# A change to a kernel

A Trainium2 kernel in Tile. Each change is traced through the code before it is run; then its result is given, and at the end why.

## The reference

~~~python
import numpy as np
import jax
import jax.numpy as jnp
def _softmax(x, axis=-1):
    return jax.nn.softmax(x, axis=axis)
def _gelu(x):
    return jax.nn.gelu(x, approximate=True)
def _silu(x):
    return jax.nn.silu(x)
def _sigmoid(x):
    return jax.nn.sigmoid(x)
def _layernorm(x, axis=-1, eps=1e-05):
    m = jnp.mean(x, axis=axis, keepdims=True)
    v = jnp.var(x, axis=axis, keepdims=True)
    return (x - m) / jnp.sqrt(v + eps)
def _scatter_add(tgt, idx, src, axis=0):
    return tgt.at[idx].add(src)
def _segment_sum(src, seg, n):
    return jax.ops.segment_sum(src, seg, n)
kernel_name = 'mk_recurrent_d1_jaxref_r8_4b7ec9'
def setup_inputs(seed: int=0):
    np.random.seed(seed)
    _w = jnp.asarray
    def _L0_attn_setup():
        import jax, jax.numpy as jnp
        import numpy as np
        import math
        B, L, D, H = (32, 64, 512, 32)
        HD = D // H
        key = jax.random.key(seed)
        ks = jax.random.split(key, 9)
        s = 1.0 / math.sqrt(D)
        return {'x': jax.random.normal(ks[0], (B, L, D), jnp.float32), 'Wq': jax.random.normal(ks[1], (D, D), jnp.float32) * s, 'bq': jax.random.normal(ks[2], (D,), jnp.float32) * s, 'Wk': jax.random.normal(ks[3], (D, D), jnp.float32) * s, 'bk': jax.random.normal(ks[4], (D,), jnp.float32) * s, 'Wv': jax.random.normal(ks[5], (D, D), jnp.float32) * s, 'bv': jax.random.normal(ks[6], (D,), jnp.float32) * s, 'Wo': jax.random.normal(ks[7], (D, D), jnp.float32) * s, 'bo': jax.random.normal(ks[8], (D,), jnp.float32) * s}
    _L0_attn_in = _L0_attn_setup()
    def _L0_ffn_setup():
        import jax, jax.numpy as jnp
        import numpy as np
        BATCH, TOK, DIM, OUT = (4, 256, 512, 512)
        E, R, TOP_K = (8, 16, 2)
        SCALING = 16.0 / R
        key = jax.random.key(seed)
        ks = jax.random.split(key, 6)
        return {'x': jax.random.normal(ks[0], (BATCH, TOK, DIM), dtype=jnp.float32), 'W_base': jax.random.normal(ks[1], (OUT, DIM), dtype=jnp.float32) / np.sqrt(DIM), 'b_base': jax.random.normal(ks[2], (OUT,), dtype=jnp.float32) * 0.01, 'W_gate': jax.random.normal(ks[3], (E, DIM), dtype=jnp.float32) * 0.01, 'A': jax.random.normal(ks[4], (E, R, DIM), dtype=jnp.float32) / np.sqrt(DIM), 'B': jax.random.normal(ks[5], (OUT, OUT // OUT * R * 0 + R), dtype=jnp.float32)[None].repeat(E, 0) * 0.0 + jax.random.normal(ks[5], (E, OUT, R), dtype=jnp.float32) * 0.02}
    _L0_ffn_in = _L0_ffn_setup()
    _d = {'L0_attn_x': _L0_attn_in['x'], 'L0_attn_Wq': _L0_attn_in['Wq'], 'L0_attn_bq': _L0_attn_in['bq'], 'L0_attn_Wk': _L0_attn_in['Wk'], 'L0_attn_bk': _L0_attn_in['bk'], 'L0_attn_Wv': _L0_attn_in['Wv'], 'L0_attn_bv': _L0_attn_in['bv'], 'L0_attn_Wo': _L0_attn_in['Wo'], 'L0_attn_bo': _L0_attn_in['bo'], 'L0_ffn_W_base': _L0_ffn_in['W_base'], 'L0_ffn_b_base': _L0_ffn_in['b_base'], 'L0_ffn_W_gate': _L0_ffn_in['W_gate'], 'L0_ffn_A': _L0_ffn_in['A'], 'L0_ffn_B': _L0_ffn_in['B']}
    _x0 = _d['L0_attn_x']
    _d['L0_attn_x'] = jax.random.normal(jax.random.fold_in(jax.random.key(seed), 1), (2, 1024, 512), dtype=_x0.dtype)
    del _x0
    return _d
def reference(L0_attn_x, L0_attn_Wq, L0_attn_bq, L0_attn_Wk, L0_attn_bk, L0_attn_Wv, L0_attn_bv, L0_attn_Wo, L0_attn_bo, L0_ffn_W_base, L0_ffn_b_base, L0_ffn_W_gate, L0_ffn_A, L0_ffn_B):
    def _L0_attn_ref(x, Wq, bq, Wk, bk, Wv, bv, Wo, bo):
        import jax, jax.numpy as jnp
        import numpy as np
        import math
        B, L, D, H = (32, 64, 512, 32)
        HD = D // H
        b, l, d = x.shape
        h, hd = (H, HD)
        q = (x @ Wq.T + bq).reshape(b, l, h, hd).transpose(0, 2, 1, 3)
        k = (x @ Wk.T + bk).reshape(b, l, h, hd).transpose(0, 2, 1, 3)
        v = (x @ Wv.T + bv).reshape(b, l, h, hd).transpose(0, 2, 1, 3)
        scores = jnp.einsum('bhqd,bhkd->bhqk', q, k) / math.sqrt(hd)
        causal = jnp.tril(jnp.ones((l, l), bool))
        scores = jnp.where(causal, scores, -jnp.inf)
        att = jax.nn.softmax(scores, axis=-1)
        out = jnp.einsum('bhqk,bhkd->bhqd', att, v)
        out = out.transpose(0, 2, 1, 3).reshape(b, l, d)
        return out @ Wo.T + bo
    def _L0_ffn_ref(x, W_base, b_base, W_gate, A, B):
        import jax, jax.numpy as jnp
        import numpy as np
        BATCH, TOK, DIM, OUT = (4, 256, 512, 512)
        E, R, TOP_K = (8, 16, 2)
        SCALING = 16.0 / R
        result = jnp.einsum('bnd,od->bno', x, W_base) + b_base
        logits = jnp.einsum('bnd,ed->bne', x, W_gate)
        probs = jax.nn.softmax(logits.astype(jnp.float32), axis=-1)
        top_p, top_i = jax.lax.top_k(probs, TOP_K)
        top_p = top_p / jnp.sum(top_p, axis=-1, keepdims=True)
        top_p = top_p.astype(x.dtype)
        route_w = jnp.sum(jax.nn.one_hot(top_i, E, dtype=x.dtype) * top_p[..., None], axis=-2)
        h = jnp.einsum('bnd,erd->bner', x, A)
        hw = h * route_w[..., None]
        delta = jnp.einsum('bner,eor->bno', hw, B)
        return result + delta * SCALING
    x = L0_attn_x
    xn = _layernorm(x, axis=-1)
    s = _L0_attn_ref(xn, L0_attn_Wq, L0_attn_bq, L0_attn_Wk, L0_attn_bk, L0_attn_Wv, L0_attn_bv, L0_attn_Wo, L0_attn_bo)
    g = _silu(_L0_ffn_ref(xn, L0_ffn_W_base, L0_ffn_b_base, L0_ffn_W_gate, L0_ffn_A, L0_ffn_B))
    x = x + s * g
    return x
~~~

## The kernel

This version passes the check below. Parts that the changes do not touch are left out, as marked.

~~~python
from contextlib import ExitStack
import concourse.bass as bass
import concourse.tile as tile
from concourse import mybir
from concourse.masks import make_identity
from concourse._compat import with_exitstack
F32 = mybir.dt.float32
F32R = mybir.dt.float32r
BF16 = mybir.dt.bfloat16
I32 = mybir.dt.int32
AF = mybir.ActivationFunctionType
ALU = mybir.AluOpType
# ... lines 13 to 15 left out
P = 128
D = 512
H = 32
HD = 16
HP = 32
VS = HD + 1
VW = H * VS + HP - VS
NG = H // 4
KC = D // P
E = 8
R = 16
ER = E * R
LN_EPS = 1e-5
NEG = -3.0e38
NF = 2 + 4 * 2 * 4
# ... lines 31 to 38 stand in the diff
            for a in (*args, *named.values()):
                if hasattr(a, "shape"):
                    n = 1
# ... lines 42 to 48 stand in the diff
def attn_gated_block(ctx: ExitStack, tc: tile.TileContext, *args):
# ... lines 50 to 57 left out
            general(general_ctx, tc, *args)
# ... lines 59 to 64 stand in the diff
    TT = C // P
    ctx.enter_context(tc.manual_schedule(engines=ENGINES))
    cst = ctx.enter_context(tc.tile_pool(name="cst", bufs=1))
    sb = ctx.enter_context(tc.tile_pool(name="sb", bufs=2))
    small = ctx.enter_context(tc.tile_pool(name="small", bufs=3))
    ps_s = ctx.enter_context(tc.tile_pool(name="ps_s", bufs=2, space=PSUM))
    dram = ctx.enter_context(tc.tile_pool(name="dram", bufs=2, space=bass.MemoryType.DRAM))
    ps_mm = ctx.enter_context(tc.tile_pool(name="ps_mm", bufs=2, space=PSUM))
    ps_av = ctx.enter_context(tc.tile_pool(name="ps_av", bufs=2, space=PSUM))
    def chunk_tile(b, c):
        return sb.tile([P, TT, D], F32, tag="x", bufs=1, name=f"x_{b}_{c}")
# ... lines 76 to 87 left out
    def pair_up(t):
# ... lines 89 to 95 stand in the diff
    def load_whole(src, name):
        t = sb.tile([P, KC, D], F32, tag="xnT", bufs=3, name=name)
# ... lines 98 to 103 left out
    b_rows = sb.tile([2 * KC, P], F32, tag="hl", bufs=1, name="b_rows")
    nc.scalar.dma_start(out=b_rows[0:KC], in_=bq.rearrange("(kc p) -> kc p", p=P))
    nc.scalar.dma_start(out=b_rows[KC : 2 * KC], in_=bk.rearrange("(kc p) -> kc p", p=P))
    wqks = [load_qk(0)]
# ... lines 108 to 132 left out
    b_sb = cst.tile([P, 2 * KC], F32, name="b_sb")
    bq_sb, bk_sb = b_sb[:, 0:KC], b_sb[:, KC : 2 * KC]
    b_less = cst.tile([P, KC], F32, name="b_less")
    b_pair = cst.tile([P, 2 * KC], F32, name="b_pair")
# ... lines 137 to 140 left out
    for par in range(2):
        ve.tensor_reduce(
            half[:, par : par + 1],
            ident.rearrange("p (s a d) -> p a s d", a=2, d=HD)[:, par],
# ... lines 145 to 156 stand in the diff
        allow_small_or_imprecise_dtypes=True,
    )
    ones = cst.tile([P, 1], F32, name="ones")
    nc.gpsimd.memset(ones, 1.0)
    W = C // HD
    dens = cst.tile([P, NB * KC * NC - 1, W], F32, name="dens")
    rc_last = cst.tile([P, 2, TT, 4], F32, name="rc_last")
    MM = 0.853
    WAIT = object()
    PAUSE = object()
    turned_at, now = {}, [0]
    xns, xnTs, kTs, qTs, vs, gs, oTs, kfs = {}, {}, {}, {}, {}, {}, {}, []
# ... lines 169 to 199 left out
    SQ = 32
    NS = P // SQ
    def layernorm_task(b, c):
# ... lines 203 to 212 left out
        for _ in range(3 if b else 2):
# ... lines 214 to 220 left out
        xnT = sb.tile([P, KC, C], F32, tag="xnT", bufs=3, name=f"xnT_{b}_{c}")
        for k0 in range(0, KC, 2):
            sq = sb.tile([P, 2, NS, TT, SQ], F32, tag="sq", bufs=1, name="sq")
            for t in range(TT):
                yield PAUSE
                ve.transpose(
                    out=sq[:, :, :, t],
                    in_=tiles[t][:, k0 * P : (k0 + 2) * P].rearrange(
                        "p (k q d) -> p k q d", k=2, q=NS
# ... lines 230 to 239 stand in the diff
                        out=xnT[q * SQ : (q + 1) * SQ, k0 : k0 + 2].rearrange(
                            "d k (i m) -> d k i m", i=NS
# ... lines 242 to 252 stand in the diff
        kT = sb.tile([P, C], F32, tag="kf", bufs=2, name="kf_0_0_0")
        xnTs[0, 0], qTs[0, 0, 0] = xnT, qT
        kfs.append(kT)
        pq = ps_av.tile([P, C], F32, tag="av", name="pq_first")
        pk = ps_av.tile([P, C], F32, tag="av", name="pk_first")
        def turn(t):
            pt = mm_tile("pt_x")
            for k in range(KC):
# ... lines 261 to 267 stand in the diff
        def project_first(ps, w, t):
            cols = slice(t * P, (t + 1) * P)
# ... lines 270 to 273 left out
        def queries(par):
            ve.tensor_scalar(
                qT[:, par], pq, bq_sb[:, 0:1], half[:, par : par + 1], ALU.add, ALU.mult
# ... lines 277 to 283 stand in the diff
        s0 = yield from statistics(first[0 : 1])
        s1 = yield from statistics(first[1 : 2])
# ... lines 286 to 292 stand in the diff
        s3 = yield from statistics(first[3 : 4])
        transform(2, s2)
        project_first(pk, wqks[0][:, 3 * KC :], 0)
# ... lines 296 to 310 left out
        kTs[0, 0, 0] = sb.tile([P, 2, C], F32R, tag="kT", bufs=4, name="kT_0_0_0")
        low = sb.tile([P, C], F32, tag="rb", bufs=1, name="low_0_0_0")
        def apart():
            ve.stream_shuffle(low, kT, PAIRED)
# ... lines 315 to 326 stand in the diff
                pq, lhsT=wqks[oc][:, k, :], rhs=xnT[:, k, :], start=k == 0, stop=k == KC - 1
# ... lines 328 to 380 stand in the diff
            matmul(
                ps,
                lhsT=xnT[:, k, t * P : (t + 1) * P],
# ... lines 384 to 397 left out
    def v_task(b, i):
        if not first_v:
            first_v.append(value_tile(b, 0))
        pv = mm_tile("pv")
        for _ in project(pv, b, i, wv_sb):
            yield MM
        ve.tensor_add(
            heads(first_v[0])[:, i, :, 0:HD],
            pv.rearrange("p (h r) -> p h r", h=H),
            bv_sb.rearrange("p (h r) -> p h r", h=H),
        )
        vs[b, i] = first_v[0][:, i]
        yield MM
    BK = C // 2
# ... lines 412 to 442 left out
    def combine_task(name, given=None):
        src, bias = weights[name]
        w = given or load_whole(src, f"w_{name}")
        for _ in range(0 if given else 3):
            yield WAIT
        at = {
            (i, j): w[:, 2 * i : 2 * i + 2, BK * j : BK * j + BK]
            for i in range(2) for j in range(2)
# ... lines 451 to 458 stand in the diff
    def issue_parts():
# ... lines 460 to 475 left out
    def qk_weights_task(n):
        oc = n % KC
# ... lines 478 to 480 left out
        else:
            if n >= 2:
# ... lines 483 to 486 left out
                yield WAIT
            w = wqks[n]
            yield from four_sums(
                {(i, j): w[:, 4 * j + 2 * i : 4 * j + 2 * i + 2] for i in range(2) for j in range(2)},
# ... lines 491 to 496 stand in the diff
        qk_ready[n] = now[0] + (2 if n >= KC else 0)
        yield WAIT
# ... lines 499 to 508 left out
        def place(n):
            s[n] = sb.tile([P, 2, BK], F32, tag=f"sum{n}", bufs=1, name=f"asum{n}")
            return s[n]
# ... lines 512 to 528 left out
    def block_task(k, slot, final, more=None):
        name, b, c = stages[k]
        at = tokens(k)
        bias = weights[name][1]
# ... lines 533 to 603 left out
    def qk_blocks_task(k):
# ... lines 605 to 611 stand in the diff
        place = {"11": 0, "21": 2, "12": 4, "22": 6, "t1": 8, "t2": 10, "t3": 12, "t4": 14}
        def product(name, a):
            ps = mm_tile(name)[:, 0:BK]
            n = place[PARTS[made[k]]]
# ... lines 616 to 619 left out
        def add(o, ps, t, more=0.0):
# ... lines 621 to 632 left out
        add(keys[0], p5, keys[0])
        add(keys[1], p5, q[1])
        yield MM
# ... lines 636 to 642 stand in the diff
    def values_task(k):
        _, b, c = stages[k]
# ... lines 645 to 650 left out
    def block_of(t):
# ... lines 652 to 658 stand in the diff
                matmul(
                    ps[:, t * BK : t * BK + BK],
                    lhsT=hwTs[b, c][:, :, 2 * i + t],
                    rhs=wB_sb[:, BK * j : BK * j + BK],
# ... lines 663 to 665 left out
        def final(i, j):
            for x in [x for x in later if x[1].__name__ == "multiply"]:
# ... lines 668 to 686 stand in the diff
        def load():
# ... lines 688 to 695 stand in the diff
                if len(xts) < 4:
                    load()
            later.append((now[0] + 1, store))
# ... lines 699 to 701 left out
    g_tiles = {}
    def routed_task(b, c):
        hl = hls.pop((b, c))
# ... lines 705 to 709 left out
        def over(t):
            return t.unsqueeze(2).to_broadcast([P, TT, E])
        mx = each("mx")
        ve.tensor_reduce(mx, lg, AX.X, ALU.max)
# ... lines 714 to 720 stand in the diff
            key = every(f"key{n}")
            ve.tensor_tensor(key, p, over(m), ALU.is_equal)
            ve.tensor_tensor(
                key, key, rev.unsqueeze(1).to_broadcast([P, TT, E]), ALU.mult
# ... lines 725 to 747 left out
        sq = sb.tile([P, NS, TT, SQ], F32, tag="sq", bufs=1, name="hsq")
        ve.transpose(
# ... lines 750 to 769 stand in the diff
        hl = sb.tile([P, TT, ER + E], F32, tag="hl", bufs=1, name="hl")
        for t in range(TT):
# ... lines 772 to 778 stand in the diff
    def outputs(b, c):
        if (b, c) not in oTs:
            oTs[b, c] = sb.tile([P, KC, C], F32, tag="oT", name=f"oT_{b}_{c}")
        return oTs[b, c]
    def post(n, b, oc, c, avs):
# ... lines 784 to 788 left out
        back = dram.tile([2, 4, C], F32, tag="back", name="back")
        def leave():
            for par, t in enumerate((o, avs)):
                nc.sync.dma_start(
                    out=den[par].rearrange("s j w -> s (j w)"), in_=t[HD - par :: HP]
# ... lines 794 to 805 stand in the diff
            for par in range(2):
                nc.sync.dma_start(out=avs[HD - par :: HP], in_=back[par])
        def finish():
            rb = sb.tile([P, C], F32, tag="rb", bufs=1, name="rb")
# ... lines 810 to 829 stand in the diff
            ve.reciprocal(rc[:, a], pt2[:, a, :, HD - a])
# ... lines 831 to 839 left out
    turns, turned, posts, posted, later, patient, last_out = [], [], {}, [], [], [], []
# ... lines 841 to 848 left out
# ... lines 849 to 857 stand in the diff
            out=xt, in_=x[b, c * C : (c + 1) * C].rearrange("(t p) d -> p t d", p=P)
        )
        for t in range(TT):
            bases[t] = xt[:, t]
# ... lines 862 to 885 left out
        for _ in project_out(po, b, c, t, 0, KC):
# ... lines 887 to 891 left out
        for _ in project_out(po, b, c, t, 0, KC - 1):
# ... lines 893 to 931 left out
        steps = []
        for par in range(2):
# ... lines 934 to 941 left out
        steps = []
        for par in range(2):
# ... lines 944 to 951 left out
    units = [(b, oc, c) for b in range(NB) for oc in range(KC) for c in range(NC)]
    for n in range(1, 2 * KC * NB, 4):
        units[n], units[n + 1] = units[n + 1], units[n]
    plan, starts = [], {}
    for u in units:
# ... lines 957 to 963 stand in the diff
            self.due, self.steps, self.cost, self.after = due, steps, cost, after
            self.takes, self.frees, self.uses = dict(takes), dict(frees), uses
            self.ready = ready or (lambda: True)
            self.begun = self.waiting = False
            self.left = cost
            for u in uses:
                users[u] = users.get(u, 0) + 1
            tasks.append(self)
# ... lines 972 to 998 left out
    def stage(task, what, due, cost, takes, uses, ready, frees=()):
# ... lines 1000 to 1015 left out
    for b in range(NB):
        for c in range(NC):
            s0 = starts[b, 0, c]
            xn = [("xnT", b, c)]
            if not b and not c:
                room["x"] -= 1
# ... lines 1022 to 1036 stand in the diff
                elif oc or b or c:
                    stage(
                        qk_blocks_task, ("qk", b, c, oc), starts[b, oc, c] - 5, 7 * MM, takes, xn,
                        turned_,
                    )
            if not b and not c:
# ... lines 1043 to 1049 stand in the diff
                    3, combine_task("v", wv_sb), 0.0, after=5, uses=[("xnT", "wv")],
                )
                for n, name in enumerate(("gate", "out")):
                    Task(
                        (20, 31)[n], combine_task(name), 0.0, after=(9, 22)[n], takes={"xnT": 1},
                        frees={"xnT": 1}, ready=lambda n=n: len(combined) > n,
# ... lines 1056 to 1068 left out
            Task(
                done - 16 - early, route_task(b, c), TT * KC * MM * (ER + E) / D, takes={"hl": 1}, uses=xn,
                ready=turned_,
            )
            Task(
                done - 14 - early, routed_task(b, c), 0.0, takes={"hwT": 1}, frees={"hl": 1},
                ready=lambda u=(b, c): now[0] > projected_at.get(u, now[0]),
# ... lines 1076 to 1087 stand in the diff
                before = starts[b, KC - 1, c] + 2
                Task(len(plan) - 9, bases_task(b, c), 0.0, after=before - 12, takes={"xnT": 2})
                n = len(units) - 3
                Task(len(plan) - 12, test_task(0, n, 0), 0.0, after=before - 10)
# ... lines 1092 to 1112 left out
    for k, task in summed.items():
        task.due = staged[k].due - int(staged[k].cost / 1.7) + 1 if k else -9
    tasks.sort(key=lambda x: x.due)
    total = sum(x.cost for x in tasks)
# ... lines 1117 to 1123 stand in the diff
        if not 0 < n < len(plan):
# ... lines 1125 to 1137 stand in the diff
        for x in tasks:
            x.waiting = False
    def fill(n):
# ... lines 1141 to 1147 stand in the diff
            turns.remove(turn)
            turn[1]()
        begin = len(plan) - 3
        even = (total - spent) / max(1, len(plan) - n)
# ... lines 1152 to 1158 left out
        share = spent + even
# ... lines 1160 to 1167 left out
        while True:
            free = [x for x in tasks if x.cost and x.released(n)]
            if not free or free[0].due > n + 1:
                due = [x.steps.__name__ for x in tasks if x.cost and x.due <= n + 1]
                if due:
# ... lines 1173 to 1205 stand in the diff
        for x in [x for x in tasks if not x.cost]:
            if not x.released(n):
                continue
# ... lines 1209 to 1213 left out
            x.waiting = said is WAIT
        clock[0] = begins
        issue_parts()
        for _ in range(1 if active or len(plan) - 5 < n < len(plan) else 2):
# ... lines 1218 to 1221 left out
        for par, kt, q0, _, _ in plan[n][1]:
            last_pieces.setdefault((par, q0 == C - P), []).append((n, kt, q0))
    def scores(n):
        (b, oc, c), pieces, _, _ = plan[n]
        ss = [ps_s.tile([P, 2, C], F32, tag="s", name=f"s{p}") for p in range(2)]
        for m, (par, kt, q0, w, col) in enumerate(pieces):
# ... lines 1228 to 1231 left out
            for half_ in range(halves):
                for s in range(4):
                    rows = slice(32 * s, 32 * s + 32)
                    nc.tensor.matmul(
                        ss[s // 2][:, s % 2, col : col + w],
                        lhsT=keys[rows, kt % TT * P : kt % TT * P + P],
                        rhs=q[rows, halves * par + half_, q0 : q0 + w],
                        start=m + half_ == 0,
# ... lines 1240 to 1248 stand in the diff
        (b, oc, c), pieces, _, _ = plan[n]
        cols = [col for _, kt, q0, _, col in pieces if kt * P == c * C + q0]
# ... lines 1251 to 1267 stand in the diff
            avs_now.clear()
        ends = (b, oc, c) == units[-1]
        closed = []
        for par, kt, q0, w, col in pieces:
# ... lines 1272 to 1289 left out
        ve.ready = clock[0] + 2.0
# ... lines 1291 to 1315 left out
    for n, ((b, oc, c), _, _, is_last) in enumerate(plan):
# ... lines 1317 to 1356 left out
):
    nc = tc.nc
    NB, L, _ = x.shape
    NCH = L // 256
    cst = ctx.enter_context(tc.tile_pool(name="cst", bufs=1))
    sb = ctx.enter_context(tc.tile_pool(name="sb", bufs=2))
    small = ctx.enter_context(tc.tile_pool(name="small", bufs=3))
    ps_s = ctx.enter_context(tc.tile_pool(name="ps_s", bufs=2, space=PSUM))
    ps_mm = ctx.enter_context(tc.tile_pool(name="ps_mm", bufs=2, space=PSUM))
# ... lines 1366 to 1386 left out
    bk_sb = load_b(bk, "bk_sb")
# ... lines 1388 to 1403 left out
        pattern=[[-1, P]], channel_multiplier=1,
# ... lines 1405 to 1409 left out
        pattern=[[1, P]], channel_multiplier=-1,
# ... lines 1411 to 1413 left out
        rev, pattern=[[-1, E]], base=E, channel_multiplier=0,
# ... lines 1415 to 1423 left out
        kt = cst.tile([P, H, HP], F32, name=f"ktok{n}")
# ... lines 1425 to 1433 left out
        ve = small.tile([P, 1], F32, tag="ve", name="ve")
# ... lines 1435 to 1437 left out
        xn = sb.tile([P, D], F32, tag="xn", bufs=1, name="xn")
        nc.vector.tensor_scalar(xn, xt, mv[:, 0:1], rstd, ALU.subtract, ALU.mult)
        pt = ps_tr.tile([P, D], F32, tag="tr", name="pt_x")
        for k in range(KC):
            nc.tensor.transpose(pt[:, k * P : (k + 1) * P], xn[:, k * P : (k + 1) * P], ident)
        xnT = sb.tile([P, KC, P], F32, tag="xnT", name="xnT")
        nc.scalar.copy(xnT.rearrange("p k t -> p (k t)"), pt)
        return xnT
    def project(ps, xnT, w, stop=True):
# ... lines 1447 to 1451 left out
        ph = ps_mm.tile([P, D], F32, tag="mm", name="ph")
# ... lines 1453 to 1460 left out
        pr = small.tile([P, E], F32, tag="pr", name="pr")
# ... lines 1462 to 1491 left out
        pt = ps_tr.tile([P, D], F32, tag="tr", name="pt_h")
        nc.tensor.transpose(pt[:, 0:P], hw.rearrange("p e r -> p (e r)"), ident)
        hwT = sb.tile([P, P], F32, tag="hwT", name="hwT")
# ... lines 1495 to 1517 left out
        kT = sb.tile([P, NG, 256], F32, tag="kT", bufs=5, name=f"kT_{b}_{c}")
        kTs.append(kT)
        qT = sb.tile([P, NG, 256], F32, tag="qT", name=f"qT_{b}_{c}")
# ... lines 1521 to 1644 left out
                    pt = sb.tile([P, 2, 512], F32, tag="pt", bufs=4, name="pt")
# ... lines 1646 to 1665 left out
            rc = small.tile([P, 2, 4], F32, tag="rc", name="rc")
# ... lines 1667 to 1691 left out
        def __init__(self, b, c):
            self.gen, self.said = front(b, c), None
# ... lines 1694 to 1707 left out
        qT, gs = cur.rest()
# ... lines 1709 to 1751 left out
~~~

## The check

Each version is built for the chip and then run in the instruction-level simulator with its race detector on. The run must end, and the outputs must be finite and agree with the reference within bounds. A version can fail by a data race, a semaphore race, a deadlock, NaN or inf, wrong values, a read of memory that it has not written, or a refusal by the build. The simulator fills memory that was never written with NaN and refuses most reads of bytes that still belong to an earlier tile. Tile gives a tile its slot at its first write; tiles of one tag take their slots in the order in which the code first writes them, while other ready work may be reordered; a deadlock over slots is found when the kernel is built.

## Change 1, to the kernel above

~~~diff
--- before.py
+++ after.py
@@ -31,8 +31,8 @@
 WARM = 3
 Z_LOW, Z_HIGH = 1.0e-20, 1.0e20
 class Metered:
-    def __init__(self, engine):
-        self.engine, self.ready, self.free = engine, 0.0, 0.0
+    def __init__(self, engine, rate=930):
+        self.engine, self.ready, self.free, self.rate = engine, 0.0, 0.0, rate
     def __getattr__(self, name):
         def run(*args, **named):
             sizes = [1]
@@ -42,7 +42,7 @@
                     for k in a.shape[1:]:
                         n *= k
                     sizes.append(n)
-            self.free = max(self.free, self.ready) + 0.09 + max(sizes) / 930
+            self.free = max(self.free, self.ready) + 0.09 + max(sizes) / self.rate
             return getattr(self.engine, name)(*args, **named)
         return run
 @with_exitstack
@@ -59,6 +59,7 @@
 def direct(ctx, tc, sound, x, wq, wk, wv, wo, wb, wa, wg, wB, bq, bk, bv, bo, bb, out):
     nc = tc.nc
     ve = Metered(nc.vector)
+    act = Metered(nc.scalar, 1020)
     NB, L, _ = x.shape
     C = 512
     NC = L // C
@@ -89,7 +90,7 @@
         raw, paired = (
             t[:, i * KC : (i + 2) * KC].rearrange("p k o -> p (k o)") for i in (2, 0)
         )
-        nc.scalar.copy(
+        act.copy(
             paired.rearrange("p (g r a) -> p g a r", a=2, r=HD),
             raw.rearrange("p (g a r) -> p g a r", a=2, r=HD),
         )
@@ -145,12 +146,6 @@
             AX.XY,
             ALU.add,
         )
-    causal = cst.tile([P, P], F32, name="causal")
-    nc.gpsimd.memset(causal, 1.0)
-    nc.gpsimd.affine_select(
-        out=causal, in_=causal, compare_op=ALU.is_ge, fill=0.0, base=0,
-        pattern=[[1, P]], channel_multiplier=-1,
-    )
     rev = cst.tile([P, E], F32, name="rev")
     nc.gpsimd.iota(
         rev, pattern=[[-1, E]], base=E, channel_multiplier=0,
@@ -230,10 +225,11 @@
                     ),
                 )
             scr = dram.tile([NS, SQ, 2, NS, TT * SQ], F32, tag="scr", name="scr")
-            nc.sync.dma_start(
-                out=scr.rearrange("i d k q m -> (i d) (k q m)"),
-                in_=sq.rearrange("p k q t r -> p (k q t r)"),
-            )
+            def store(sq=sq, scr=scr):
+                nc.sync.dma_start(
+                    out=scr.rearrange("i d k q m -> (i d) (k q m)"),
+                    in_=sq.rearrange("p k q t r -> p (k q t r)"),
+                )
             def place(k0=k0, scr=scr):
                 for q in range(NS):
                     nc.sync.dma_start(
@@ -242,11 +238,12 @@
                         ),
                         in_=scr[:, :, :, q].rearrange("i d k m -> d k i m"),
                     )
-            later.append((now[0] + 1, place))
+            later.append((now[0] + b, store))
+            later.append((now[0] + b + 1, place))
             for _ in range(0 if k0 else 1 + b):
                 yield WAIT
         xnTs[b, c] = xnT
-        turned_at[b, c] = now[0]
+        turned_at[b, c] = now[0] + b
     def first_task():
         xnT = sb.tile([P, KC, C], F32, tag="xnT", bufs=3, name="xnT_0_0")
         qT = sb.tile([P, 2, C], F32, tag="qT", bufs=2, name="qT_0_0_0")
@@ -261,7 +258,7 @@
                 nc.tensor.transpose(
                     pt[:, k * P : (k + 1) * P], first[t][:, k * P : (k + 1) * P], ident
                 )
-            nc.scalar.copy(
+            act.copy(
                 xnT[:, :, t * P : (t + 1) * P], pt.rearrange("p (k t) -> p k t", k=KC)
             )
             turned_at[0, 0] = now[0] - 5
@@ -277,7 +274,7 @@
             )
         def keys(t0, t1):
             cols = slice(t0 * P, t1 * P)
-            nc.scalar.activation(kT[:, cols], pk[:, cols], AF.Identity, bias=bk_sb[:, 0:1])
+            act.activation(kT[:, cols], pk[:, cols], AF.Identity, bias=bk_sb[:, 0:1])
         def transform(t, s):
             normalize(first[t : t + 1], *s)
             turn(t)
@@ -286,7 +283,7 @@
         transform(0, s0)
         b_ps = mm_tile("b_ps")[:, 0 : 2 * KC]
         nc.tensor.transpose(b_ps, b_rows, ident[0 : 2 * KC, 0 : 2 * KC])
-        nc.scalar.copy(b_sb, b_ps)
+        act.copy(b_sb, b_ps)
         s2 = yield from statistics(first[2 : 3])
         transform(1, s1)
         project_first(pq, wqks[0][:, 2 * KC : 3 * KC], 0)
@@ -315,12 +312,18 @@
             split_keys(kTs[0, 0, 0], low, low)
             later.append((now[0] + 1, lambda: place_keys(kTs[0, 0, 0], low)))
         later.append((0, lambda: pair_up(wqks[1])))
-        later.append((3, lambda: pair_up(wqks[0])))
-        later.append((3, apart))
+        paired = lambda: pair_up(wqks[0])
+        costs[paired], costs[apart] = (1.1, 5), (1.1, 6)
+        later.append((3, paired))
+        later.append((4, apart))
         yield 2 * MM
     def qk_task(b, oc, c):
         xnT = xnTs[b, c]
         qk_begun.append((b, oc, c))
+        qT, kT = split_tiles(b, oc, c)
+        qf = sb.tile([P, C], F32, tag="qf", bufs=2, name=f"qf_{b}_{oc}_{c}")
+        kf = sb.tile([P, C], F32, tag="kf", bufs=2, name=f"kf_{b}_{oc}_{c}")
+        bias_q, bias_k = (b_pair[:, n + oc : n + oc + 1] for n in (0, KC))
         pq = mm_tile("pq")
         for k in range(KC):
             matmul(
@@ -328,53 +331,66 @@
             )
             if k < KC - 1:
                 yield MM
-        qf = sb.tile([P, C], F32, tag="qf", bufs=1, name=f"qf_{b}_{oc}_{c}")
-        nc.scalar.activation(qf, pq, AF.Identity, bias=b_pair[:, oc : oc + 1])
+        act.activation(qf, pq, AF.Identity, bias=bias_q)
+        split_queries(qT, qf)
         yield MM
         pk = mm_tile("pk")
         for k in range(KC):
             matmul(
                 pk, lhsT=wqks[oc][:, KC + k, :], rhs=xnT[:, k, :], start=k == 0, stop=k == KC - 1
             )
+            if k == KC - 2:
+                copy_remainder(qT)
+                later.append((now[0], lambda: place_queries(qT)))
             if k < KC - 1:
                 yield MM
-        kf = sb.tile([P, C], F32, tag="kf", bufs=2, name=f"kf_{b}_{oc}_{c}")
-        nc.scalar.activation(kf, pk, AF.Identity, bias=b_pair[:, KC + oc : KC + oc + 1])
+        if c:
+            act.activation(
+                kT, pk.unsqueeze(1).to_broadcast([P, 2, C]), AF.Identity, bias=bias_k
+            )
+            ve.tensor_scalar(kf, pk, bias_k, None, ALU.add)
+            ve.tensor_tensor(kf, kf, kT[:, 0].bitcast(F32), ALU.subtract)
+        else:
+            act.activation(kf, pk, AF.Identity, bias=bias_k)
+            split_keys(kT, kf, kf)
+        later.append((now[0], lambda: place_keys(kT, kf)))
         qk_done[b, oc, c] = now[0]
-        splits.append((now[0], lambda: split(b, oc, c, qf, kf, 0)))
         yield MM
     def split_keys(kT, kf, low):
-        nc.scalar.activation(kT, kf.unsqueeze(1).to_broadcast([P, 2, C]), AF.Copy)
+        act.activation(kT, kf.unsqueeze(1).to_broadcast([P, 2, C]), AF.Copy)
         ve.tensor_tensor(low, kf, kT[:, 0].bitcast(F32), ALU.subtract)
     def place_keys(kT, low):
         for par in range(2):
             nc.sync.dma_start(out=kT[1 - par :: 2, par].bitcast(F32), in_=low[par::2])
-    def split(b, oc, c, qf, kf, wait=1):
+    def split_tiles(b, oc, c):
         qT = sb.tile([P, 4, C], F32R, tag="qT", bufs=2, name=f"qT_{b}_{oc}_{c}")
         kT = sb.tile([P, 2, C], F32R, tag="kT", bufs=4, name=f"kT_{b}_{oc}_{c}")
         qTs[b, oc, c], kTs[b, oc, c] = qT, kT
+        return qT, kT
+    def split_queries(qT, qf):
+        high = qT.rearrange("p (a h) c -> p a h c", a=2)[:, :, 0]
+        act.activation(high, qf.unsqueeze(1).to_broadcast([P, 2, C]), AF.Copy)
+        ve.tensor_tensor(qT[:, 1], qf, qT[:, 0].bitcast(F32), ALU.subtract)
+    def copy_remainder(qT):
+        act.activation(qT[:, 3], qT[:, 1].bitcast(F32), AF.Copy)
+    def place_queries(qT):
+        for par in range(2):
+            both = qT[:, 2 * par : 2 * par + 2].bitcast(F32)
+            nc.sync.dma_start(out=both[1 - par :: 2], in_=both[par::2])
+    def split(b, oc, c, qf, kf):
+        qT, kT = split_tiles(b, oc, c)
         split_keys(kT, kf, kf)
         def queries():
-            high = qT.rearrange("p (a h) c -> p a h c", a=2)[:, :, 0]
-            nc.scalar.activation(high, qf.unsqueeze(1).to_broadcast([P, 2, C]), AF.Copy)
-            ve.tensor_tensor(qT[:, 1], qf, qT[:, 0].bitcast(F32), ALU.subtract)
+            split_queries(qT, qf)
             room["acc"] += 1
+            later.append((now[0] + 1, remainder))
         def remainder():
-            nc.scalar.activation(qT[:, 3], qT[:, 1].bitcast(F32), AF.Copy)
-        def place():
-            for par in range(2):
-                both = qT[:, 2 * par : 2 * par + 2].bitcast(F32)
-                nc.sync.dma_start(out=both[1 - par :: 2], in_=both[par::2])
-        if wait:
-            later.append((now[0] + 1, queries))
-            later.append((now[0] + 1, lambda: place_keys(kT, kf)))
-            later.append((now[0] + 2, remainder))
-            later.append((now[0] + 3, place))
-        else:
-            queries()
-            place_keys(kT, kf)
-            remainder()
-            place()
+            copy_remainder(qT)
+            later.append((now[0] + 1, lambda: place_queries(qT)))
+        by = starts[b, oc, c]
+        costs[queries], costs[remainder] = (1.1, by - 4), (0.6, by - 3)
+        later.append((now[0] + 1, queries))
+        later.append((now[0] + 1, lambda: place_keys(kT, kf)))
     def project(ps, b, i, w, stop=True):
         xnT, t = xnTs[b, i // TT], i % TT
         for k in range(KC):
@@ -451,8 +467,9 @@
         }
         yield from four_sums(at, {int(t[1]): at[p] for t, p in IN_PLACE.items()})
         kept = dram.tile([P, KC, D], F32, tag=f"kept_{name}", bufs=1, name="kept")
+        ve.tensor_tensor(bias[:, BK:D], bias[:, BK:D], bias[:, 0:BK], ALU.subtract)
+        yield WAIT
         nc.sync.dma_start(out=kept, in_=w)
-        ve.tensor_tensor(bias[:, BK:D], bias[:, BK:D], bias[:, 0:BK], ALU.subtract)
         combined[name], kept_at[name] = kept, now[0]
         for _ in range(2):
             yield WAIT
@@ -491,6 +508,7 @@
                 {t: w[:, 2 * KC + 2 * t - 2 : 2 * KC + 2 * t] for t in range(1, 5)},
             )
             qk_kept[oc] = dram.tile([P, 4 * KC, P], F32, tag=f"kept_qk{oc}", bufs=1, name="kept")
+            yield WAIT
             nc.sync.dma_start(out=qk_kept[oc], in_=w)
             for _ in range(2):
                 yield WAIT
@@ -605,7 +623,7 @@
         _, b, c, oc = stages[k]
         at, w = tokens(k), wqks[b * KC + oc]
         qk_begun.append((b, oc, c))
-        qf = sb.tile([P, C], F32, tag="qf", bufs=1, name=f"qf_{b}_{oc}_{c}")
+        qf = sb.tile([P, C], F32, tag="qf", bufs=2, name=f"qf_{b}_{oc}_{c}")
         kf = sb.tile([P, C], F32, tag="kf", bufs=2, name=f"kf_{b}_{oc}_{c}")
         q, keys = ([t[:, i * BK : i * BK + BK] for i in range(2)] for t in (qf, kf))
         less, bias = b_less[:, oc : oc + 1], b_pair[:, KC + oc : KC + oc + 1]
@@ -636,7 +654,7 @@
         add(keys[0], product("q3", s[3]), keys[0])
         yield MM
         add(q[1], product("q4", at(1, 1)), q[1], less)
-        splits.append((now[0] + 1, lambda: split(b, oc, c, qf, kf)))
+        splits.append((now[0] + 1, lambda: split(b, oc, c, qf, kf), (b, oc, c)))
         qk_done[b, oc, c] = now[0]
         ended[0] += 1
         yield MM
@@ -652,7 +670,10 @@
         return lambda i, j: t[:, 2 * i : 2 * i + 2, BK * j : BK * j + BK]
     def gate_task(k):
         _, b, c = stages[k]
-        gt = sb.tile([P, TT, D], F32, tag="g", bufs=2, name=f"g_{b}_{c}")
+        gt = sb.tile([P, TT, D], F32, tag="g", bufs=1, name=f"g_{b}_{c}")
+        away = (b, c) != (NB - 1, NC - 1)
+        kept = dram.tile([P, TT, D], F32, tag="kept_g", name="kept_g") if away else None
+        stored = []
         g = block_of(gt)
         def more(ps, i, j, start):
             for t in range(2):
@@ -668,19 +689,25 @@
                 later.remove(x)
                 x[1]()
             sg = sb.tile([P, 2, BK], F32, tag="tmp", bufs=1, name="sg")
-            nc.scalar.activation(sg, g(i, j), AF.Tanh, scale=0.5)
+            act.activation(sg, g(i, j), AF.Tanh, scale=0.5)
             def multiply():
                 ve.scalar_tensor_tensor(g(i, j), sg, 1.0, g(i, j), ALU.add, ALU.mult)
+                if away:
+                    later.append((now[0] + 1, store))
+            def store():
+                nc.sync.dma_start(out=block_of(kept)(i, j), in_=g(i, j))
+                stored.append((i, j))
+                if len(stored) == 4:
+                    g_tiles[b, c] = kept
             later.append((now[0] + 1, multiply))
         yield from block_task(k, g, final, more)
         for t in range(TT):
             gs[b, c * TT + t] = gt[:, t]
-        g_tiles[b, c] = gt
     def out_task(k):
         _, b, c = stages[k]
         y, g = block_of(chunk_tile(b, c)), block_of(g_tiles[b, c])
         order = [(0, 0), (1, 1), (0, 1), (1, 0)]
-        xts = {}
+        xts, gts = {}, {}
         def block(t, i, j):
             rows = slice(c * C + BK * i, c * C + BK * i + BK)
             return t[b, rows, BK * j : BK * j + BK].rearrange("(t p) o -> p t o", p=P)
@@ -688,8 +715,10 @@
             i, j = order[len(xts)]
             xts[i, j] = sb.tile([P, 2, BK], F32, tag="xr", name=f"xr_{b}_{c}_{i}{j}")
             nc.sync.dma_start(out=xts[i, j], in_=block(x, i, j))
+            gts[i, j] = sb.tile([P, 2, BK], F32, tag="gr", name=f"gr_{b}_{c}_{i}{j}")
+            nc.sync.dma_start(out=gts[i, j], in_=g(i, j))
         def final(i, j):
-            ve.scalar_tensor_tensor(y(i, j), y(i, j), 0.5, g(i, j), ALU.mult, ALU.mult)
+            ve.scalar_tensor_tensor(y(i, j), y(i, j), 0.5, gts[i, j], ALU.mult, ALU.mult)
             ve.tensor_tensor(y(i, j), y(i, j), xts[i, j], ALU.add)
             def store():
                 nc.sync.dma_start(out=block(out, i, j), in_=y(i, j))
@@ -714,7 +743,7 @@
         pr = every("pr")
         ve.tensor_tensor(pr, lg, over(mx), ALU.subtract)
         yield WAIT
-        nc.scalar.activation(pr, pr, AF.Exp)
+        act.activation(pr, pr, AF.Exp)
         def top(p, n):
             m = each(f"m{n}")
             ve.tensor_reduce(m, p, AX.X, ALU.max)
@@ -750,20 +779,23 @@
             out=sq.rearrange("p q t r -> p t q r"),
             in_=hw.rearrange("p t (q d) -> p t q d", q=NS),
         )
-        hwT = sb.tile([P, NS, TT, SQ], F32, tag="hwT", bufs=1, name="hwT")
+        hwT = sb.tile([P, NS, TT, SQ], F32, tag="hwT", bufs=2, name="hwT")
         scr = dram.tile([NS, SQ, NS, TT * SQ], F32, tag="hscr", name="hscr")
-        nc.sync.dma_start(
-            out=scr.rearrange("i d q m -> (i d) (q m)"), in_=sq.rearrange("p q t r -> p (q t r)")
-        )
+        def store():
+            nc.sync.dma_start(
+                out=scr.rearrange("i d q m -> (i d) (q m)"),
+                in_=sq.rearrange("p q t r -> p (q t r)"),
+            )
         def place():
             for q in range(NS):
                 nc.sync.dma_start(
                     out=hwT[q * SQ : (q + 1) * SQ].rearrange("d i t r -> d i (t r)"),
                     in_=scr[:, :, q].rearrange("i d m -> d i m"),
                 )
-        later.append((now[0] + 1, place))
+        later.append((now[0] + 1, store))
+        later.append((now[0] + 2, place))
         hwTs[b, c] = hwT
-        turned_at[b, c, "h"] = now[0]
+        turned_at[b, c, "h"] = now[0] + 1
     hls, hwTs, projected_at = {}, {}, {}
     qk_begun = [(0, 0, 0)]
     def route_task(b, c):
@@ -772,7 +804,7 @@
             ph = mm_tile("ph")[:, 0 : ER + E]
             for _ in project(ph, b, c * TT + t, wag_sb):
                 yield MM * (ER + E) / D
-            nc.scalar.copy(hl[:, t], ph)
+            act.copy(hl[:, t], ph)
             yield MM * (ER + E) / D
         hls[b, c] = hl
         projected_at[b, c] = now[0]
@@ -794,12 +826,17 @@
                 )
         def spread():
             nc.sync.dma_start(out=dens[:, u], in_=den.rearrange("a s j w -> (a s j) w"))
+        def give_back(rc):
+            nc.sync.dma_start(
+                out=back.rearrange("a s (j w) -> (a s j) w", w=W), in_=rc
+            )
         def merge():
             rc = small.tile([P, W], F32, tag="rc", bufs=1, name="rc")
             ve.reciprocal(rc, dens[:, u])
-            nc.sync.dma_start(
-                out=back.rearrange("a s (j w) -> (a s j) w", w=W), in_=rc
-            )
+            if wait:
+                later.append((now[0] + 1, lambda: give_back(rc)))
+            else:
+                give_back(rc)
             ve.tensor_scalar(avs, avs, half[:, 1:2], None, ALU.mult)
             ve.scalar_tensor_tensor(o, o, half[:, 0:1], avs, ALU.mult, ALU.add)
         def collect():
@@ -810,20 +847,20 @@
             ve.stream_shuffle(rb, avs, [HD] * HD + [HD - 1] * HD)
             ve.tensor_tensor(o, o, rb, ALU.mult)
             posts.setdefault((b, c), []).append(now[0])
-        wait = 0 if (b, oc, c) == units[-2] else 1
+        wait = 0 if (b, oc, c) in (units[-2], (NB - 1, KC - 1, 0)) else 1
         later.append((n + 2, leave))
         later.append((n + 3, spread))
         if wait:
             patient.extend((merge, finish))
         later.append((n + 4 + wait, merge))
-        later.append((n + 5 + wait, collect))
-        later.append((n + 7 + wait, finish))
+        later.append((n + 5 + 2 * wait, collect))
+        later.append((n + 7 + 2 * wait, finish))
     def post_tile(b, oc, c, t, avs):
         pt2 = mm_tile("pt_o")[:, 0 : 2 * P].rearrange("p (a s r) -> p a s r", a=2, s=4)
         for a in avs:
             nc.tensor.transpose(pt2[:, a].rearrange("p s r -> p (s r)"), avs[a], ident)
         if not last_out:
-            last_out.append(sb.tile([P, TT, P], F32, tag="qf", bufs=1, name="olast"))
+            last_out.append(sb.tile([P, TT, P], F32, tag="qf", bufs=2, name="olast"))
         rc = rc_last[:, :, t]
         heads = last_out[0][:, t].rearrange("p (s a d) -> p a s d", s=4, a=2)
         for a in avs:
@@ -849,9 +886,9 @@
     def turn_last(b, c, t):
         pt = mm_tile("pt_y")[:, 0:P]
         nc.tensor.transpose(pt, last_out[0][:, t], ident)
-        nc.scalar.copy(oTs[b, c][:, KC - 1, t * P : t * P + P], pt)
+        act.copy(oTs[b, c][:, KC - 1, t * P : t * P + P], pt)
         turned.append(t)
-    bases, whole_wo, splits = {}, [], []
+    bases, whole_wo, splits, costs = {}, [], [], {}
     def bases_task(b, c):
         xt = sb.tile([P, TT, D], F32, tag="xnT", bufs=3, name="x_last")
         nc.sync.dma_start(
@@ -957,7 +994,7 @@
         starts[u] = len(plan)
         steps = unit_steps(u[2]) if u != units[-1] else last_steps(u[2])
         plan += [(u, s, n == 0, n == len(steps) - 1) for n, s in enumerate(steps)]
-    room = {"x": 1, "xnT": 2, "qT": 2, "kT": 4, "v": 3, "hl": 1, "hwT": 1, "g": 2, "acc": 1}
+    room = {"x": 1, "xnT": 2, "qT": 2, "kT": 4, "v": 3, "hl": 1, "hwT": 2, "g": 1, "acc": 2}
     users = {}
     class Task:
         def __init__(self, due, steps, cost, after=-9, takes=(), ready=None, frees=(), uses=()):
@@ -1022,15 +1059,15 @@
                 Task(1, first_task(), 8 * MM, takes={"xnT": 1, "qT": 1, "kT": 1}, uses=xn)
             else:
                 Task(
-                    s0 - 12 if b else -9, layernorm_task(b, c), 0.0, after=s0 - (40 if c == 0 else 30) if b else -9,
+                    s0 - 12 if b else -9, layernorm_task(b, c), 0.0, after=s0 - (44 if c == 0 else 30) if b else -9,
                     takes={"x": 1, "xnT": 1}, frees={"x": 1},
                 )
-            turned_ = lambda u=(b, c): now[0] > turned_at.get(u, now[0]) + 3
+            turned_ = lambda u=(b, c): now[0] > turned_at.get(u, now[0]) + (3 if u[0] else 2)
             for oc in range(KC):
                 takes = {"acc": 1}
                 if (b, oc, c) in units[1:3]:
                     Task(
-                        starts[b, oc, c] - (1 if c else 2), qk_task(b, oc, c), 8 * MM, takes=takes, uses=xn,
+                        starts[b, oc, c] - (1 if c else 2), qk_task(b, oc, c), 8 * MM, takes=takes | {"qT": 1, "kT": 1}, uses=xn, frees=takes,
                         ready=lambda u=units[units.index((b, oc, c)) - 1], t=turned_: u in qk_begun
                         and t() and (u == units[0] or now[0] >= starts[units[1]]),
                     )
@@ -1043,7 +1080,7 @@
                 room["v"] -= 1
                 for t in range(TT):
                     Task(
-                        s0 + (1, 3, 5, 3)[t], v_task(b, t), 4 * MM, uses=xn + [("xnT", "wv")],
+                        s0 + (1, 2.9, 5, 2.9)[t], v_task(b, t), 4 * MM, uses=xn + [("xnT", "wv")],
                         ready=turned_,
                     )
                 Task(
@@ -1076,12 +1113,12 @@
             )
             stage(
                 gate_task, ("gate", b, c), done - (4 if (b, c) != (NB - 1, NC - 1) else 17), 18 * MM, {"g": 1}, xn + [("hwT", b, c)],
-                lambda u=(b, c, "h"): now[0] > turned_at.get(u, now[0]) + 2,
+                lambda u=(b, c, "h"): now[0] > turned_at.get(u, now[0]) + 2, {"g": 1},
             )
             if (b, c) != (NB - 1, NC - 1):
                 by = min(len(plan) - 3, done + (21 if c else 22 if b else 30))
                 stage(
-                    out_task, ("out", b, c), by, 14 * MM, {"x": 1}, [("g", b, c)],
+                    out_task, ("out", b, c), by, 14 * MM, {"x": 1}, [],
                     lambda b=b, c=c: normalized(b, c) == KC and (b, c) in g_tiles, {"x": 1},
                 )
             else:
@@ -1117,7 +1154,7 @@
     last_work = 13 * MM
     spent = 0.0
     late, active = [], []
-    SV = 1.65
+    SV = 1.9
     clock = [15.0]
     def late_by(n, begins, more):
         free = ve.free + more
@@ -1125,13 +1162,7 @@
             return free - begins
         if plan[n - 1][3] and plan[n - 1][0] != units[-1]:
             free = max(free, begins + 2.0) + 1.3
-        m = mask_time(n)
-        if m:
-            free = max(max(free, begins + 2.0) + m / 2, begins + 3.0) + m / 2
         return free - (begins + SV + 1.7 + 0.7)
-    def mask_time(n):
-        _, _, c = plan[n][0]
-        return 0.68 * sum(kt * P == c * C + q0 for _, kt, q0, _, _ in plan[n][1])
     def turn_late():
         late.sort(key=lambda x: x[0])
         late.pop(0)[1]()
@@ -1141,7 +1172,6 @@
         nonlocal spent
         now[0], begun_at = n, spent
         within = 0 <= n < len(plan)
-        causal_here = within and mask_time(n)
         for x in tasks:
             x.waiting = False
         for turn in [turn for turn in turns if turn[0] <= n]:
@@ -1173,33 +1203,31 @@
                     assert late, (n, due)
                     turn_late()
                     continue
-                if not free or spent + (MM / 2 if causal_here or n < 12 else MM / 8) >= share:
+                if not free or spent + (MM / 2 if n < 12 else MM / 8) >= share:
                     break
             task = active[0] if active else free[0]
-            if (
-                task.steps.__name__ == "qk_blocks_task" and task.due > n + 1
-                and causal_here and spent - begun_at > 1.5 * MM
-            ):
-                break
             active[:] = [task]
-            ve.ready = clock[0] + SV + spent - begun_at + MM
+            ve.ready = act.ready = clock[0] + SV + spent - begun_at + MM
             cost = task.step()
             if cost is None or cost is WAIT:
                 task.waiting = True
                 active.clear()
             else:
                 spent += cost
-        ve.ready = 0.0
+        ve.ready = act.ready = 0.0
         begins = clock[0] + max(2.3, SV + spent - begun_at)
         enough = lambda: late_by(n + 1, begins, 0.65) > 0
+        calm = lambda more: act.free + more < begins + 0.75
         for x in [x for x in splits if x[0] <= n]:
-            if room["qT"] and room["kT"]:
+            if room["qT"] and room["kT"] and (calm(1.1) or n >= starts[x[2]] - 5):
                 splits.remove(x)
                 room["qT"] -= 1
                 room["kT"] -= 1
                 x[1]()
         for x in [x for x in later if x[0] <= n]:
             if x[0] == n and x[1] in patient and enough():
+                continue
+            if x[1] in costs and not calm(costs[x[1]][0]) and n < costs[x[1]][1]:
                 continue
             later.remove(x)
             x[1]()
@@ -1240,9 +1268,10 @@
                         stop=m == len(pieces) - 1 and half_ == halves - 1,
                     )
         pts = []
+        act.ready = clock[0] + 0.7
         for pair in range(2):
             pt = sb.tile([P, 2, C], F32, tag="pt", bufs=3, name="pt")
-            nc.scalar.activation(pt, ss[pair], AF.Exp, scale=0.25)
+            act.activation(pt, ss[pair], AF.Exp, scale=0.25)
             pts.append(pt)
         return pts
     def masked(n, pt):
@@ -1251,17 +1280,17 @@
         if cols:
             gap = cols[-1] - cols[0]
             for pair in range(2):
-                ve.ready = clock[0] + 2.0 + pair
                 if gap == C // 2:
-                    d = pt[pair].rearrange("p h (m q) -> p h m q", m=2)[:, :, :, 0:P]
-                    mask = causal.unsqueeze(1).unsqueeze(1).to_broadcast([P, 2, 2, P])
+                    ds = [pt[pair].rearrange("p h (m q) -> p (h m) q", m=2)[:, :, 0:P]]
                 elif gap:
-                    d = pt[pair].rearrange("p h (m q) -> p h m q", q=P)[:, :, 0::3, :]
-                    mask = causal.unsqueeze(1).unsqueeze(1).to_broadcast([P, 2, 2, P])
+                    ds = [pt[pair][:, h].rearrange("p (m q) -> p m q", q=P)[:, 0::3] for h in range(2)]
                 else:
-                    d = pt[pair][:, :, cols[0] : cols[0] + P]
-                    mask = causal.unsqueeze(1).to_broadcast([P, 2, P])
-                ve.tensor_tensor(d, d, mask, ALU.mult)
+                    ds = [pt[pair][:, :, cols[0] : cols[0] + P]]
+                for d in ds:
+                    nc.gpsimd.affine_select(
+                        out=d, in_=d, compare_op=ALU.is_ge, fill=0.0, base=0,
+                        pattern=[[0, d.shape[1]], [1, P]], channel_multiplier=-1,
+                    )
     def values(n, pt):
         (b, oc, c), pieces, is_first, is_last = plan[n]
         if is_first:
~~~

### Trace

1. The hunks, in order.
- `Metered` gains `rate`; `act` wraps `nc.scalar`, and copies and activations go through it.
- `causal` is deleted; masking becomes `affine_select` on `pt`.
- Layernorm `sq`: its store moves into `later`, and `turned_at` gains `b`.
- `pair_up(wqks[0])` and `apart` get cost gates.
- `qk_task` makes qT/kT at its start and splits inline; `qf` goes to 2 bufs.
- The `kept` stores move one WAIT later.
- The gate spills `g` to DRAM `kept_g`; `out_task` reloads it as `gr`; `g` has 1 buf.
- The `hsq` store is deferred; `hwT` has 2 bufs.
- `give_back` is split from `merge`, with new collect and finish times.
- `room`, due values, `SV`, `late_by` and the break rules change.

2. Meter. `__getattr__` runs only for missing names, so `ready`, `free` and `rate` are plain attributes. `run` forwards arguments unchanged. The emitted instruction is the same.

3. Mask. `pt[pair]` is [128,2,512]. With gap 256, h steps 512 and m steps 256, so `(h m)` is one dim of step 256, count 4, sliced to 128 columns. With gap 384, `[:, 0::3]` gives blocks 0 and 3 per h, [128,2,128]. With a single column block the slice is [128,2,128]. Pattern `[[0, d.shape[1]], [1, P]]` with multiplier -1 keeps q - p >= 0, which is the deleted mask. The operand is SBUF fp32, and GpSimd is barred from PSUM (the Trainium skill, PSUM page). Tile orders exp, select and matmul. No printed use of `causal` survives.

4. Space per partition. `causal` -512 B, `qf` +2048, `g` -8192, `gr` 2 × 2048 = +4096, `hwT` +2048. Net -512 B, so no growth.

5. `qk_task`. `split_queries` writes qT 0, 2 and 1, `copy_remainder` writes 3 from 1, and only then is `place_queries` queued. It copies between opposite parities, so the DMA does not overlap itself. For c=1, kT receives rounded pk + bias in both halves, kf receives pk + bias on VectorE, and kT[:,0] is subtracted before `place_keys`. One PSUM input is used, and Tile serialises the two engines on its bank. The lambdas capture names never rebound in that generator.

6. Does `qk_task` break room counts? `takes | {...}` adds qT and kT, and `frees=takes` returns only acc. The old path returned acc in `queries`; the block path still does. Unit (0,1,0) takes the second qT. Unit (0,0,1) waits for `now[0] >= starts[units[1]]`; where qT is returned is left out, but the count prevents an early third tile. Its kf is written after seven MM yields.

7. Can (0,0,1) read `wqks[0]` before pairing? For c=0 the widths 512, 384+128 and 256+256 give about 5 steps, so it may start in fill 5, and cost tasks precede `later` there. Pairing is tried at 3 and 4 and is forced only at 5. Two exps put `act.free` near clock + 0.7 + 2.19 = 2.9; adding 1.1 gives 4.0. `begins` + 0.75 is at least 3.05, and about 4.75 when 2.1 of work is spent. Fills 3 and 4 carry the v task due 5, of 4 MM, so pairing should be calm by then. Likely closed, by numbers rather than by a guard.

8. Deferred `sq`. Zero-cost tasks step after the `later` loop. For b=0, k0=0 queues the store in fill n; after one WAIT the next transposes are in fill n+1, behind that fill's `later` loop. For b=1, the store at n+1 again precedes resumption after two WAITs. The place follows its store in list order. After k0=2, a routed task in the same fill could claim the slot first; its `done - 14 - early` and the layernorm times keep them apart as far as printed.

9. `turned_at`. For b=0, place runs in fill n+1 and readers need now > n+2. For b=1, place runs at n+2 and readers need now > n+4. For hwT, place is at n+2 and readers need now > n+3. Closed.

10. Gate spill. `multiply` runs, then `store` a fill later; `g_tiles` is set only after four stores, and `out_task` needs the key. All four blocks are therefore written before a load. With `g` at one slot, its room returns at task end while the last multiply and store are pending. Successive gate dues lie 13 or more steps apart ((1,0) at about len-30, (1,1) at len-17), and other tasks lie between them. The third DRAM `kept_g` tile comes long after out(0,0). `gts[i,j]` is loaded beside `xts[i,j]` before `final`.

11. `give_back`. With wait=1, merge is at end+5, `give_back` at end+6, collect at end+7. Can a patient merge slip? It may, by one fill, because `x[0] == n` skips it once. Merge at end+6 appends `give_back` for end+7 behind the already listed collect, so collect would read `back` before its write is traced. That is a real hole if `enough()` holds in that fill.

12. How often does `enough()` hold? `late_by` needs ve.free + 0.65 beyond begins + 4.3, or ve.free past begins + 2.35 when `plan[n-1][3]`. `ve.ready` in the fill is begins + 0.85, and a 256-column add costs about 0.37. The mask terms that used to raise the value are gone, and `SV` rose by 0.25. Slippage needs more than 1.5 us of VectorE backlog in that fill. The branch for n+1 outside the plan is not met: units[-2] and (NB-1, KC-1, 0) have wait 0, and earlier merges fall well inside. The hole is conditional; the full schedule is not printed.

13. rc has 1 buf: merge fills it and `give_back` reads it one fill later, while merges are 5 or more fills apart. The split lists carry three fields, and the printed loop reads x[2].

14. `kf` slots. `queries` frees acc and precedes `place_keys` in one pass, or follows it when deferred; either way the read is traced before another task writes kf. The extra WAIT before each `kept` store comes before `combined`, `kept_at` and `qk_ready` are set.

15. Weighing. No fault is certain on every schedule. The riskiest new access is collect's read of `back`; it is kept in order by merge not slipping, through `return free - (begins + SV + 1.7 + 0.7)`. The second is pairing before (0,0,1). The forecast is a pass, with an unwritten read of `back` as the main alternative.

Verdict before the run: it passes the check (chance of passing: 66 in 100).

### Result

The version passed the check.

## Why change 1 passed

A near version produced NaN or inf:

~~~text
NonfiniteError: back_6696 has 2048 nan elements, 100%
~~~

From that version to this one:

~~~diff
--- before.py
+++ after.py
@@ -834,5 +834,8 @@
             rc = small.tile([P, W], F32, tag="rc", bufs=1, name="rc")
             ve.reciprocal(rc, dens[:, u])
-            later.append((now[0] + wait, lambda: give_back(rc)))
+            if wait:
+                later.append((now[0] + 1, lambda: give_back(rc)))
+            else:
+                give_back(rc)
             ve.tensor_scalar(avs, avs, half[:, 1:2], None, ALU.mult)
             ve.scalar_tensor_tensor(o, o, half[:, 0:1], avs, ALU.mult, ALU.add)
~~~

The easiest break is `collect`, which reads `back[par]` by DMA and needs `give_back` traced before it. For units with `wait` 0, `merge` is queued for n + 4 and `collect` for n + 5. The fill loop walks a list made beforehand, `for x in [x for x in later if x[0] <= n]`. An entry appended inside `merge` therefore runs no earlier than the next fill, whatever time it carries.

The near version appended `(now[0] + wait, lambda: give_back(rc))` for every unit. With `wait` 0 it ran in fill n + 5, behind `collect`, which stood in `later` already. `collect` then read unwritten DRAM. The message fits: `back` is [2, 4, 512], one `back[par]` is 4 × 512 = 2048 elements, all NaN. It names `back` but not the unit. The two versions do the same for `wait` 1, so the unit is one with `wait` 0.

The passing version calls `give_back(rc)` directly in the `else` branch, in fill n + 4. With `wait` 1 the unslipped times are merge n + 5, `give_back` n + 6 and `collect` n + 7; `5 + 2 * wait` makes that room. The rule, that an append misses the current pass, comes from the code.

On a chip. No chip run of this version is shown, and a pass in the simulator leaves that open.

The trace in hindsight. The forecast was right. Step 11 decided it: it found the right access, `collect` before `give_back`, but only for a slipped `wait` 1 merge. Step 12 mentions `wait` 0 units, yet no step tests their `else` branch, where the near version broke.

Step 12 is false in "`ve.ready` in the fill is begins + 0.85": `ve.ready` is set before `spent += cost`, so after a step of cost MM it equals the final `begins`, and it is reset to 0.0 before the `later` loop. "more than 1.5 us" falls with it; from `begins` the need is 2.35 in a unit's last step and 3.65 otherwise. Step 13 is false for `wait` 0 units: `give_back` reads `rc` in the same fill as `merge`, and that merge comes one fill sooner, so by step 7's count of 5 steps it can follow the merge of a `wait` 1 unit by 4 fills, not 5; this is harmless, because `rc` is read one fill after the earlier merge.

Steps 7, 10 and 13 rest on left-out schedule lines. The pass shows no harmful slip or early pairing at this shape; a slipped merge stays possible in the code, not run.

To carry over. When a write moves into a deferred callback queued from another callback, check for each value of the delay, zero included, whether it runs before the reader that is already in the queue.
